# A change to a kernel

A Trainium2 kernel in Tile. Each change is traced through the code before it is run; then its result is given, and at the end why.

## The kernel

This version passes the check below. Parts that the changes do not touch are left out, as marked.

~~~python
import math
from contextlib import ExitStack
import numpy as np
import concourse.bass as bass
import concourse.tile as tile
from concourse import mybir
from concourse._compat import with_exitstack
F32 = mybir.dt.float32
F16 = mybir.dt.float16
AF = mybir.ActivationFunctionType
ALU = mybir.AluOpType
AX = mybir.AxisListType
PSUM = bass.MemoryType.PSUM
DRAM = bass.MemoryType.DRAM
H, D, C = 20, 8, 160
S, T, CE = 128, 77, 256
NIP, TT = 4, 73
NG, GH = 7, 3
GW = GH * T
SCALE = 1.0 / math.sqrt(D)
MROW = 96
KST = MROW + H
G = 4
NQ = G * S
TOK = G * T
PB = 2
PQ = PB * S
PT = PB * T
NSTR = (6, 4)
DT1 = {"load": 6.0, "x": 8.0, "q": 14.0, "A": 6.0, "m": 6.0, "B": 6.0, "n": 6.0}
DT2 = {"load": 6.0, "x": 8.0, "q": 14.0, "A": 6.0, "m": 6.0, "K": 8.0, "n": 10.0}
KVDT = 4.0
OFF = (24.0, 20.0)
def nheads(g):
    return min(GH, H - GH * g)
def tile_off(g, i):
    return 0 if i == 0 else nheads(g) * T - 128
def host_consts():
    kmask = np.zeros((72, GH), np.float32)
# ... lines 40 to 55 left out
    for g in range(NG):
        ty = 1 if g == NG - 1 else 0
        for i in range(2):
            for j in range(GH):
                jj = j if j < nheads(g) else 0
                vinit[:, g, i, 24 + j] = vmask[:, ty, i, jj * D]
    mv1 = np.zeros((128, H, 86), np.float16)
    mv1[:TT, :, 85] = 1.0
    vipm = np.zeros((80, H), np.float32)
    for n in range(NIP):
        for h in range(H):
            vipm[n * H + h, h] = 1.0
# ... lines 68 to 71 left out
def xattn_kernel(ctx: ExitStack, tc: tile.TileContext, a: dict, out: bass.AP, layers=(0, 1, 2, 3)):
    nc = tc.nc
    x, ctx_t = a["x"], a["ctx_2048"]
    B = x.shape[0]
    NGRP = B // G
    NBT = min(B, 32)
    NA = B // NBT
    pools = {}
    def pool(name, bufs=1, space=None):
        kw = {"space": space} if space is not None else {}
        return ctx.enter_context(tc.tile_pool(name=name, bufs=bufs, **kw))
    cst = pool("cst")
    dram = pool("dram", 1, DRAM)
    pool_ps = ctx.enter_context(ExitStack())
    psum = pool_ps.enter_context(tc.tile_pool(name="psum0", bufs=2, space=PSUM))
    psb = {"M": 2}
    pro = ctx.enter_context(ExitStack())
    w = pro.enter_context(tc.tile_pool(name="wpro", bufs=2))
    def ps(tag, shape, dt=F32, name="m"):
        return psum.tile(shape, dt, name="ps_" + name, tag=tag, bufs=psb[tag])
    def ct(name, shape, dt=F32):
        return cst.tile(shape, dt, name=name, tag=name)
# ... lines 94 to 108 left out
    def load_w(W, transposed):
        kin = W.shape[1] if transposed else W.shape[0]
        nch = (kin + 127) // 128
        dst = w.tile([128, 2, C], F32, name="wld", tag="wld")
# ... lines 113 to 117 left out
        src = w.tile([128, 2, CE], F32, name="wsrc", tag="wsrc", bufs=1)
# ... lines 119 to 122 left out
            p_ = ps("M", [128, C])
# ... lines 124 to 137 left out
    wvh = ct("wvh", [128, 2, 4 * C], F16)
    wvl = ct("wvl", [128, 2, 4 * C], F16)
    wo = ct("wo", [128, 3, 2, C])
    nc.gpsimd.memset(wo, 0.0)
    w3 = ct("w3", [128, C])
    w3r = ct("w3r", [128, G, C])
    nc.gpsimd.memset(w3r, 0.0)
    bias3 = ct("bias3", [S, C])
    def padq(t_, l, i, rows):
        return t_[rows, l, i, 0:192].rearrange("p (g r) -> p g r", r=32)[:, :, 0:24], t_[rows, l, i, 192:208]
    def gsplit(ap):
        return ap[:, 0:144].rearrange("p (g r) -> p g r", r=24), ap[:, 144:160]
    def load_rows(W, transposed, segs):
        dst = w.tile([128, C], F32, name="wrl", tag="wrl")
# ... lines 152 to 155 left out
        src = w.tile([128, 2, 128], F32, name="wrs", tag="wrs", bufs=1)
# ... lines 157 to 159 left out
        p_ = ps("M", [128, C])
# ... lines 161 to 164 left out
    for l in (3, 0, 1, 2):
        nq, nk, nv, no, nb, tr = names[l]
        full = slice(0, 128)
        for segs, his, los in (
# ... lines 169 to 172 left out
            th = w.tile([128, C], F16, name="wqt", tag="wqt")
# ... lines 174 to 185 left out
        for nm, hi, lo in ((nk, wkh, wkl), (nv, wvh, wvl)):
            dk = load_w(a[nm], tr)
            sl = slice(l * C, (l + 1) * C)
            nc.scalar.copy(hi[:, :, sl], dk)
            nc.vector.tensor_tensor(lo[:, :, sl], dk, hi[:, :, sl], ALU.subtract)
        if l == 3:
            nc.sync.dma_start(w3, a[no][0:128, :])
            for q_ in range(4):
                nc.sync.dma_start(w3r[32 * q_:32 * q_ + 32, q_, :], a[no][128:160, :])
            nc.sync.dma_start(bias3, a[nb].rearrange("(o c) -> o c", o=1).to_broadcast([S, C]))
        elif not tr:
            for g in range(NG):
                n = nheads(g) * D
                nc.sync.dma_start(wo[32 * (g % 4):32 * (g % 4) + n, l, g // 4, :], a[no][24 * g:24 * g + n, :])
            nc.sync.dma_start(wo[24:25, l, 0, :], a[nb].rearrange("(o c) -> o c", o=1))
        else:
            src = w.tile([128, 2, CE], F32, name="wsrc", tag="wsrc", bufs=1)
# ... lines 203 to 206 left out
                p_ = ps("M", [128, C])
# ... lines 208 to 212 left out
    kipd = [dram.tile([C + 8, B, NIP], F16, name=f"kipd{i}", tag=f"kipd{i}") for i in range(2)]
    vipd = dram.tile([NA, NIP, NBT, C], F32, name="vipd", tag="vipd")
    ipT = [w.tile([128, 2, NA, 128], F16, name=f"ipT{i}", bufs=1) for i in range(2)]
    if 3 in layers:
        wkip = load_w(a["L3_xattn_W_k_ip"], False)
        wvip = load_w(a["L3_xattn_W_v_ip"], False)
        wkiph = w.tile([128, 2, C], F16, name="wkiph", bufs=1)
        wkipl = w.tile([128, 2, C], F16, name="wkipl", bufs=1)
        wviph = w.tile([128, 2, C], F16, name="wviph", bufs=1)
        wvipl = w.tile([128, 2, C], F16, name="wvipl", bufs=1)
# ... lines 223 to 225 left out
        NT = NIP * NBT
# ... lines 227 to 229 left out
        for ai in range(NA):
            ip = w.tile([128, CE], F32, name="ip", bufs=1)
            for n in range(NIP):
                nc.sync.dma_start(ip[n * NBT:(n + 1) * NBT, :], ctx_t[ai * NBT:(ai + 1) * NBT, TT + n, :])
            sq = w.tile([128, CE], F32, name="ipsq", bufs=1)
            nc.vector.tensor_tensor(sq[:NT], ip[:NT], ip[:NT], ALU.mult)
            ss = w.tile([128, 1], F32, name="ipss", bufs=1)
# ... lines 237 to 241 left out
            rr = w.tile([128, 1], F32, name="iprr", bufs=1)
            nc.vector.reciprocal(rr[:NT], ss[:NT])
            ipn = w.tile([128, CE], F32, name="ipn", bufs=1)
            nc.vector.tensor_scalar(ipn[:NT], ip[:NT], rr[:NT], None, ALU.mult)
            for src_, dst_ in ((ip, ipT), (ipn, ipnT)):
                h_ = w.tile([128, 2, CE], F16, name="iphl", bufs=1)
# ... lines 248 to 250 left out
                    p_ = ps("M", [128, 2, 128], F16)
# ... lines 252 to 254 left out
        for m0, mn in ((0, 128), (128, 32)):
            p_ = ps("M", [128, NA, 128])
# ... lines 257 to 261 left out
            kh = w.tile([128, NA, NBT, NIP], F16, name="kiph", bufs=1)
            kl = w.tile([128, NA, NBT, NIP], F16, name="kipl", bufs=1)
# ... lines 264 to 272 left out
        for ai in range(NA):
            p_ = ps("M", [128, C])
# ... lines 275 to 279 left out
            vv = w.tile([128, C], F32, name="vipsb", bufs=1)
# ... lines 281 to 284 left out
    kds = [[dram.tile([4 * C + 8, TOK], F16, name=f"kd{i}_{k}", tag=f"kd{i}_{k}") for k in range(2)] for i in range(NGRP)]
    vds = [dram.tile([G, 2 * T, 4 * C], F32, name=f"vd{i}", tag=f"vd{i}") for i in range(NGRP)]
    gds = [dram.tile([TT, 2, TOK], F16, name=f"gd{i}", tag=f"gd{i}") for i in range(NGRP)]
    NP = B // PB
    xds = [dram.tile([S, PB, C], F32, name=f"xd{i}", tag=f"xd{i}") for i in range(NP)]
    class Ring:
        def __init__(self, name, n, shape, dt=F32, space=None):
            p_ = psum if space is not None else w
            self.t = [p_.tile(shape, dt, name=f"{name}{i}", tag=f"{name}{i}", bufs=1) for i in range(n)]
            self.k = 0
        def __call__(self):
            t_ = self.t[self.k % len(self.t)]
            self.k += 1
            return t_
    def do_kv(gi):
        kd, vd = kds[gi], vds[gi]
        b0 = gi * G
        cf = ctx_t[b0:b0 + G].rearrange("b t f -> (b t) f")
        cx = w.tile([128, 3, CE], F32, name="cx", bufs=1)
        nc.sync.dma_start(cx[:, 0:2, :], cf[0:256].rearrange("(k p) f -> p k f", p=128))
        nc.sync.dma_start(cx[:52, 2, :], cf[256:308])
        ch = w.tile([128, 2, 3, CE], F16, name="ch", bufs=1)
        cT = [w.tile([128, 2, TOK], F16, name=f"cT{i}", bufs=2) for i in range(2)]
# ... lines 308 to 312 left out
            p_ = ps("M", [128, 2, TOK], F16, name="cT")
# ... lines 314 to 318 left out
        for m in range(5):
            p_ = ps("M", [128, TOK], name="kp")
# ... lines 321 to 325 left out
            kh = w.tile([128, TOK], F16, name="kh")
            kl = w.tile([128, TOK], F16, name="kl")
# ... lines 328 to 331 left out
            if m == 4:
                nc.sync.dma_start(kd[0][640:648, :], kh[0:8])
                nc.sync.dma_start(kd[1][640:648, :], kl[0:8])
            yield "kv"
        for k_, n in ((0, 128), (1, 128), (2, 52)):
            vs = w.tile([128, 4 * C], F32, name="vs", bufs=2)
            for o0, on in ((0, 480), (480, 160)):
                p_ = ps("M", [128, 480], name="vp")
# ... lines 340 to 354 left out
        p_ = ps("M", [TT, G, T], name="gram")
        for b in range(G):
            for part in range(2):
                k_ = 0
                for c in range(2):
                    for i, j in ((0, 0), (0, 1), (1, 0)):
                        lh = cT[i][:, c, b * T:b * T + TT]
                        if part == 0:
                            nc.tensor.matmul(p_[:, b, 0:TT], lh, cT[j][:, c, b * T:b * T + TT], start=(k_ == 0), stop=(k_ == 5))
                        else:
                            rh = ipnT[j][:, c, ai, :NIP * NBT].rearrange("p (n b) -> p n b", b=NBT)[:, :, bb + b]
                            nc.tensor.matmul(p_[:, b, TT:T], lh, rh, start=(k_ == 0), stop=(k_ == 5))
                        k_ += 1
        gg = w.tile([TT, 2, TOK], F16, name="gg", bufs=1)
        nc.scalar.copy(gg[:, 0], p_.rearrange("p b t -> p (b t)"))
        nc.vector.tensor_tensor(gg[:, 1], p_.rearrange("p b t -> p (b t)"), gg[:, 0], ALU.subtract)
        nc.sync.dma_start(gds[gi], gg)
        yield "kv"
    def load_kblk(st, pi, l):
        gi, hf = divmod(pi, G // PB)
        kd, kb = kds[gi], kblks[st]
        nt = T if l < 3 else TT
        kc = kcs()
        for sl_, i in ((0, 0), (1, 1), (2, 0)):
            nc.sync.dma_start(kc[24 * sl_:24 * sl_ + 24], kd[i][l * C:l * C + 168, hf * PT:(hf + 1) * PT].rearrange("(g r) t -> r g t", r=24))
        if l == 3:
            ki = w.tile([72, NG, PB, NIP], F16, name="ki", tag=f"ki{st}", bufs=1)
            for sl_, i in ((0, 0), (1, 1), (2, 0)):
                nc.sync.dma_start(ki[24 * sl_:24 * sl_ + 24], kipd[i].rearrange("(g r) b n -> r g b n", r=24)[:, :, pi * PB:pi * PB + PB, :])
        kcv = kc.rearrange("p g (b t) -> p b g t", b=PB)
        for j in range(GH):
            ng = NG if j < 2 else NG - 1
            m_ = kmask[0:72, j:j + 1]
            nc.vector.tensor_scalar(kb[0:72, :, 0:ng, j * T:j * T + nt], kcv[:, :, 0:ng, 0:nt], m_, None, ALU.mult)
            if l == 3:
                nc.vector.tensor_scalar(kb[0:72, :, 0:ng, j * T + TT:(j + 1) * T], ki[:, 0:ng].rearrange("p g b n -> p b g n"), m_, None, ALU.mult)
        return kb
    def load_vblk(st, pi, l):
        gi, hf = divmod(pi, G // PB)
        vb = vblks[st]
        for i in range(2):
            vf = vfs()
            nc.sync.dma_start(vf, vds[gi][hf * PB:(hf + 1) * PB, 26 * i:26 * i + 128, l * C:(l + 1) * C].rearrange("b p c -> p b c"))
            for b in range(PB):
                nc.gpsimd.tensor_tensor(
                    vb[:, b, 0:6, i, 0:24], vf[:, b, 0:144].rearrange("p (g r) -> p g r", r=24),
                    vmask[:, 0:1, i, :].to_broadcast([128, 6, 24]), ALU.mult)
            nc.gpsimd.tensor_tensor(vb[:, :, 6, i, 0:16], vf[:, :, 144:160], vmask[:, 1:2, i, 0:16].to_broadcast([128, PB, 16]), ALU.mult)
        return vb
    def do_q(st, xs, l):
        xhl = w.tile([128, PB, 384], F16, name="xhl", tag=f"xhl{st}", bufs=1)
        xT = w.tile([128, 3, PQ], F16, name="xT", tag=f"xT{st}", bufs=1)
        nc.scalar.copy(xhl[:, :, 160:320], xs)
        nc.vector.tensor_copy(xhl[:, :, 320:384], xs[:, :, 96:160])
        nc.gpsimd.tensor_tensor(xhl[:, :, 0:160], xs, xhl[:, :, 160:320], ALU.subtract)
        pA_ = ps("M", [128, 3, PQ], F16, name="xT")
        for i in (2, 1, 0):
            for b in range(PB):
                nc.tensor.transpose(pA_[:, i, b * S:(b + 1) * S], xhl[:, b, i * 128:(i + 1) * 128], ident16)
        nc.scalar.copy(xT, pA_)
        yield "x"
        qs = qss[st]
        qhl = w.tile([128, 2, 2, PQ], F16, name="qhl", tag=f"qhl{st}", bufs=1)
        pq = ps("M", [128, 2, PQ], name="q")
        for hf in range(2):
            for k_, (i, sl_) in enumerate(((3, 2), (1, 1), (2, 1), (0, 0))):
                nc.tensor.matmul(pq[:, hf], wq[:, l, i, hf * 128:(hf + 1) * 128], xT[:, sl_, :], start=(k_ == 0), stop=(k_ == 3))
        nc.scalar.copy(qhl[:, 0], pq)
        nc.vector.tensor_tensor(qhl[:, 1], pq, qhl[:, 0], ALU.subtract)
        qd = dram.tile([2, 2 * 128, PQ], F16, name="qd", tag=f"qd{st}", bufs=1)
        nc.sync.dma_start(qd.rearrange("t (f p) n -> p (t f) n", p=128), qhl.rearrange("p t f n -> p (t f) n"))
        for slot, t_ in ((0, 0), (1, 0), (2, 1)):
            nc.sync.dma_start(qs[24 * slot:24 * slot + 24], qd[t_].rearrange("(g r) n -> r g n", r=32)[0:24, 0:NG])
        yield "q"
    def do_max(st, qs, kb, l, ipS=None):
        nt = T if l < 3 else TT
        m16 = w.tile([128, PB, H], F16, name="m16", tag=f"m16{st}", bufs=1)
        for b in range(PB):
            for i in range(4):
                gs = range(2 * i, min(NG, 2 * i + 2))
                nh = sum(nheads(g) for g in gs)
                pa = ps("A", [128, 2 * GW], name="A")
                for k_, g in enumerate(gs):
                    wd = nheads(g) * T
                    nc.tensor.matmul(pa[:, k_ * GW:k_ * GW + wd], qs[0:96, g, b * S:(b + 1) * S], kb[0:96, b, g, 0:wd], start=True, stop=True)
                v = pa[:, 0:nh * T].rearrange("p (h t) -> p h t", t=T)
                nc.vector.tensor_reduce(m16[:, b, 6 * i:6 * i + nh], v[:, :, 0:nt], AX.X, ALU.max)
                if ipS is not None:
                    nc.scalar.copy(ipS[:, b, :, 6 * i:6 * i + nh].rearrange("p n h -> p h n"), v[:, :, TT:T])
            yield "A"
        pm = ps("M", [H, PB, S], F16, name="mT")
        for k_ in range(PB):
            nc.tensor.transpose(pm[:, k_, :], m16[:, k_, :], ident16)
        mT = w.tile([H, PB * S], F16, name="mT", tag=f"mT{st}", bufs=1)
        nc.scalar.copy(mT, pm.rearrange("p b s -> p (b s)"))
        nc.sync.dma_start(qs[MROW:KST], mT[:, None, :].to_broadcast([H, NG, PB * S]))
        yield "m"
    def do_layer(st, pi, l, xs):
        kb = load_kblk(st, pi, l)
        vb = load_vblk(st, pi, l)
        yield "load"
        yield from do_q(st, xs, l)
        qs = qss[st]
        yield from do_max(st, qs, kb, l)
        pv = pvs()
        for b in range(PB):
            for hf in range(2):
                gs = list(range(4 * hf, min(NG, 4 * hf + 4)))
                for i in range(2):
                    pb = pbs()
                    for k_, g in enumerate(gs):
                        o = tile_off(g, i)
                        nc.tensor.matmul(pb[:, k_, :], kb[0:KST, b, g, o:o + 128], qs[0:KST, g, b * S:(b + 1) * S], start=True, stop=True)
                    P = Ps()
                    nc.scalar.activation(P[:, 0:len(gs)], pb[:, 0:len(gs)], AF.Exp, scale=SCALE)
                    for k_, g in enumerate(gs):
                        c0 = 32 * (g % 4)
                        nc.tensor.matmul(pv[c0:c0 + 27, b, hf, :], vb[:, b, g, i, 0:27], P[:, k_, :], start=(i == 0), stop=(i == 1))
            yield "B"
        t1, at = t1s(), ats()
        rd = w.tile([128, 16, 3], F32, name="rd", tag=f"rd{st}", bufs=1)
        nc.vector.transpose(t1, pv.rearrange("p b h s -> p (b h s)"))
        tv = t1.rearrange("p (k r) -> p k r", r=32)
        nc.vector.reciprocal(rd, tv[:, :, 24:27])
        tn_ = tv[:, :, 0:24].rearrange("p k (j d) -> p k j d", d=D)
        nc.gpsimd.tensor_tensor(tn_, tn_, rd[:, :, :, None].to_broadcast([128, 16, 3, D]), ALU.mult)
        nc.vector.tensor_copy(tv[:, :, 24:25], one16)
        nc.vector.transpose(at.rearrange("p b h s -> p (b h s)"), t1)
        po = ps("M", [128, PB, C], name="out")
        for k_ in range(PB):
            nc.tensor.matmul(po[:, k_, :], at[:, k_, 0, :], wo[:, l, 0, :], start=True, stop=False)
            nc.tensor.matmul(po[:, k_, :], at[0:96, k_, 1, :], wo[0:96, l, 1, :], start=False, stop=True)
        nc.vector.tensor_tensor(xs, po, xs, ALU.add)
        yield "n"
    def do_layer3(st, pi, xs):
        gi, hf = divmod(pi, G // PB)
        b0 = pi * PB
        ai, bb = divmod(b0, NBT)
        hb = slice(hf * PB, (hf + 1) * PB)
        kb = load_kblk(st, pi, 3)
        v3 = w.tile([TT, PB, C], F32, name="v3", tag=f"v3{st}", bufs=1)
        nc.sync.dma_start(v3, vds[gi][hb, 0:TT, 3 * C:4 * C].rearrange("b t c -> t b c"))
        vip = w.tile([80, PB, C], F32, name="vip", tag=f"vip{st}", bufs=1)
        gg = w.tile([TT, 2, PT], F16, name="gg", tag=f"gg{st}", bufs=1)
        nc.sync.dma_start(gg, gds[gi][:, :, hf * PT:(hf + 1) * PT])
        gh, gl = (gg[:, i].rearrange("p (b t) -> p b t", b=PB) for i in range(2))
        for n in range(NIP):
            srcd = vipd[ai, n, bb:bb + PB, :]
            nc.sync.dma_start(vip[n * H:(n + 1) * H], srcd[None].to_broadcast([H, PB, C]))
        for b in range(PB):
            vv = vip[:, b].rearrange("p (h d) -> p h d", d=D)
            nc.gpsimd.tensor_tensor(vv, vv, vipm[:, :, None].to_broadcast([80, H, D]), ALU.mult)
        ipS = w.tile([128, PB, NIP, H], F32, name="ipS", tag=f"ipS{st}", bufs=1)
        yield "load"
        yield from do_q(st, xs, 3)
        qs = qss[st]
        yield from do_max(st, qs, kb, 3, ipS)
        sm = w.tile([128, PB, H, 13], F32, name="sm", tag=f"sm{st}", bufs=1)
        nsq = w.tile([128, PB, H], F32, name="nsq", tag=f"nsq{st}", bufs=1)
        nc.gpsimd.tensor_tensor(xs, xs, bias3[:, None, :].to_broadcast([S, PB, C]), ALU.add)
        for b in range(PB):
            mh, ml = mvs()
            nc.vector.tensor_copy(mh[0:TT, :, 0:T], gh[:, b:b + 1, :].to_broadcast([TT, H, T]))
            nc.vector.tensor_copy(ml[0:TT, :, 0:T], gl[:, b:b + 1, :].to_broadcast([TT, H, T]))
            vv = v3[:, b].rearrange("p (h d) -> p h d", d=D)
            nc.gpsimd.tensor_copy(mh[0:TT, :, 77:85], vv)
            nc.gpsimd.tensor_tensor(ml[0:TT, :, 77:85], vv, mh[0:TT, :, 77:85], ALU.subtract)
            ph, pl = phl()
            PA = PAs()
            for i in range(4):
                gs = range(2 * i, min(NG, 2 * i + 2))
                nh = sum(nheads(g) for g in gs)
                pa = xps()
                for k_, g in enumerate(gs):
                    wd = nheads(g) * T
                    nc.tensor.matmul(pa[:, k_ * GW:k_ * GW + wd], qs[0:KST, g, b * S:(b + 1) * S], kb[0:KST, b, g, 0:wd], start=True, stop=True)
                v = pa[:, 0:nh * T].rearrange("p (h t) -> p h t", t=T)
                nc.scalar.activation(PA[:, 6 * i:6 * i + nh, :], v[:, :, 0:TT], AF.Exp, scale=SCALE)
            yield "K"
            for i in range(5):
                pb = xps()[0:TT].rearrange("p (k s) -> p k s", s=S)
                for k_ in range(4):
                    g, j = divmod(4 * i + k_, GH)
                    nc.tensor.matmul(pb[:, k_, :], kb[0:KST, b, g, j * T:j * T + TT], qs[0:KST, g, b * S:(b + 1) * S], start=True, stop=True)
                P = P3s()
                nc.scalar.activation(P, pb, AF.Exp, scale=SCALE)
                hsl = slice(4 * i, 4 * i + 4)
                nc.scalar.copy(ph[0:TT, hsl], P)
                nc.gpsimd.tensor_tensor(pl[0:TT, hsl], P, ph[0:TT, hsl], ALU.subtract)
            yield "K"
            for i in range(4):
                pk = xps()[:, 0:430].rearrange("p (k t) -> p k t", t=86)
                for k_ in range(5):
                    h = 5 * i + k_
                    nc.tensor.matmul(pk[:, k_, :], ph[:, h, :], mh[:, h, :], start=True, stop=False)
                    nc.tensor.matmul(pk[:, k_, :], ph[:, h, :], ml[:, h, :], start=False, stop=False)
                    nc.tensor.matmul(pk[:, k_, :], pl[:, h, :], mh[:, h, :], start=False, stop=True)
                hsl = slice(5 * i, 5 * i + 5)
                tmp = tmps()
                for k_ in range(5):
                    h = 5 * i + k_
                    nc.vector.scalar_tensor_tensor(tmp, pk[:, k_, 0:TT], 1.0, PA[:, h, :], ALU.mult, ALU.mult, accum_out=nsq[:, b, h:h + 1])
                nc.scalar.copy(sm[:, b, hsl, :], pk[:, :, TT:86])
            yield "K"
        den = sm[:, :, :, 12]
        nrm = w.tile([128, PB, H], F32, name="nrm", tag=f"nrm{st}", bufs=1)
        nc.vector.tensor_scalar(nsq, nsq, 1e-30, None, ALU.max)
        nc.scalar.activation(nrm, nsq, AF.Ln)
        nc.scalar.activation(nrm, nrm, AF.Exp, scale=0.5)
        nc.vector.scalar_tensor_tensor(nrm, den, 1e-12, nrm, ALU.mult, ALU.max)
        r2 = w.tile([128, PB, H], F32, name="r2", tag=f"r2{st}", bufs=1)
        nc.vector.reciprocal(r2, nrm)
        u = w.tile([128, PB, NIP, H], F32, name="u", tag=f"u{st}", bufs=1)
        mx = w.tile([128, PB, H], F32, name="mx", tag=f"mx{st}", bufs=1)
        uh = u.rearrange("p b n h -> p b h n")
        nc.vector.tensor_tensor(uh, sm[:, :, :, 0:4], r2[:, :, :, None].to_broadcast([128, PB, H, NIP]), ALU.mult)
        nc.vector.scalar_tensor_tensor(u, ipS, 2.0 * SCALE, u, ALU.mult, ALU.add)
        nc.vector.tensor_reduce(mx, uh, AX.X, ALU.max)
        nc.vector.tensor_tensor(u, u, mx[:, :, None, :].to_broadcast([128, PB, NIP, H]), ALU.subtract)
        nc.scalar.activation(u, u, AF.Exp, scale=0.5)
        sm2 = w.tile([128, PB, H], F32, name="sm2", tag=f"sm2{st}", bufs=1)
        nc.vector.tensor_reduce(sm2, uh, AX.X, ALU.add)
        rs = w.tile([128, PB, H], F32, name="rs", tag=f"rs{st}", bufs=1)
        nc.vector.reciprocal(rs, sm2)
        nc.vector.tensor_scalar(rs, rs, fmask, None, ALU.mult)
        rdn = w.tile([128, PB, H], F32, name="rdn", tag=f"rdn{st}", bufs=1)
        nc.vector.reciprocal(rdn, den)
        tn = w.tile([128, PB, H, D], F32, name="tn", tag=f"tn{st}", bufs=1)
        nc.vector.tensor_tensor(u, u, rs[:, :, None, :].to_broadcast([128, PB, NIP, H]), ALU.mult)
        nc.vector.tensor_tensor(tn, sm[:, :, :, 4:12], rdn[:, :, :, None].to_broadcast([128, PB, H, D]), ALU.mult)
        yield "n"
        pp = ps("M", [80, PB, S], name="pT")
        for b in range(PB):
            nc.tensor.transpose(pp[:, b, :], u[:, b].rearrange("p n h -> p (n h)"), ident)
        pT = w.tile([80, PB, S], F32, name="pT", tag=f"pT{st}", bufs=1)
        nc.scalar.copy(pT, pp)
        t0 = ps("M", [128, PB, S], name="t0")
        for b in range(PB):
            tb = tn[:, b].rearrange("p h d -> p (h d)")
            nc.tensor.matmul(t0[:, b, :], tb[:, 0:128], ident, start=True, stop=False)
            nc.tensor.matmul(t0[:, b, :], vip[:, b, 0:128], pT[:, b, :], start=False, stop=True)
        at0 = w.tile([128, PB, S], F32, name="at0", tag=f"at0{st}", bufs=1)
        nc.scalar.copy(at0, t0)
        t1 = ps("M", [32 * PB, S], name="t1")
        for b in range(PB):
            tb = tn[:, b].rearrange("p h d -> p (h d)")
            nc.tensor.matmul(t1[32 * b:32 * b + 32, :], tb[:, 128:160], ident, start=True, stop=False)
        for b in range(PB):
            nc.tensor.matmul(t1[32 * b:32 * b + 32, :], vip[:, b, 128:160], pT[:, b, :], start=False, stop=True)
        at1 = w.tile([32 * PB, S], F32, name="at1", tag=f"at1{st}", bufs=1)
        nc.vector.tensor_copy(at1, t1)
        yield "n"
        po = ps("M", [128, PB, C], name="out")
        for k_ in range(PB):
            nc.tensor.matmul(po[:, k_, :], at0[:, k_, :], w3, start=True, stop=False)
            nc.tensor.matmul(po[:, k_, :], at1, w3r[0:32 * PB, k_, :], start=False, stop=True)
        nc.vector.tensor_tensor(xs, po, xs, ALU.add)
        nc.sync.dma_start(out[b0:b0 + PB].rearrange("b s c -> s b c"), xs)
        yield "n"
    def run(gens, dts):
        live = [[t0_, k_, g_] for k_, (t0_, g_) in enumerate(gens)]
        while live:
            e = min(live, key=lambda r_: (r_[0], r_[1]))
            try:
                e[0] += dts[next(e[2])]
            except StopIteration:
                live.remove(e)
    def const_tiles(n, with_v):
        for i in range(n):
            kb = w.tile([128, PB, NG, GW], F16, name=f"kb{i}", bufs=1)
            for b in range(PB):
                (nc.gpsimd if b % 2 else nc.vector).memset(kb[:, b], 0.0)
                nc.sync.dma_start(kb[MROW:KST, b], a["c_kind"])
            kblks.append(kb)
            q_ = w.tile([128, NG, PQ], F16, name=f"qs{i}", bufs=1)
            nc.gpsimd.memset(q_, 0.0)
            qss.append(q_)
            if with_v:
                vb = w.tile([128, PB, NG, 2, 32], F32, name=f"vb{i}", bufs=1)
                for b in range(PB):
                    nc.sync.dma_start(vb[:, b].rearrange("p a b c -> p (a b c)"), a["c_vinit"])
                vblks.append(vb)
    kblks, vblks, qss = [], [], []
    with ExitStack() as p1:
        w = p1.enter_context(tc.tile_pool(name="w1", bufs=2))
        psum = p1.enter_context(tc.tile_pool(name="psum1", bufs=2, space=PSUM))
        psb = {"A": 2, "M": 2}
        NS = min(NSTR[0], NP)
        const_tiles(NS, True)
        pvs = Ring("pv", 2, [128, PB, 2, S], space=PSUM)
        pbs = Ring("pb", 2, [128, 4, S], space=PSUM)
        for p_ in pvs.t:
            nc.vector.memset(p_, 1.0)
        Ps = Ring("P", 4, [128, 4, S])
        t1s = Ring("t1", 2, [128, 512])
        ats = Ring("at", 2, [128, PB, 2, S])
        kcs = Ring("kc", 2, [72, NG, PT], F16)
        vfs = Ring("vf", 2, [128, PB, C])
        todo = list(range(NP))
        def kv_all():
            for gi in range(NGRP):
                yield from do_kv(gi)
        def stream1(st):
            while todo:
                pi = todo.pop(0)
                xs = w.tile([128, PB, C], F32, name="xs", tag=f"xs{st}", bufs=2)
                nc.sync.dma_start(xs, x[pi * PB:(pi + 1) * PB].rearrange("b s c -> s b c"))
                for l in layers:
                    if l < 3:
                        yield from do_layer(st, pi, l, xs)
                if 3 in layers:
                    nc.sync.dma_start(xds[pi], xs)
                else:
                    nc.sync.dma_start(out[pi * PB:(pi + 1) * PB].rearrange("b s c -> s b c"), xs)
        run([(-20.0 * KVDT, kv_all())] + [(OFF[0] * st, stream1(st)) for st in range(NS)], dict(DT1, kv=KVDT))
    kblks, qss = [], []
    with ExitStack() as p2:
        w = p2.enter_context(tc.tile_pool(name="w2", bufs=2))
        psum = p2.enter_context(tc.tile_pool(name="psum2", bufs=2, space=PSUM))
        psb = {"A": 2, "M": 3}
        NS2 = min(NSTR[1], NP) if 3 in layers else 0
        const_tiles(NS2, False)
        xps = Ring("xp", 3, [128, 512], space=PSUM)
        P3s = Ring("P3", 2, [TT, 4, S])
        PAs = Ring("PA", 2, [128, H, TT])
        tmps = Ring("tmp", 2, [128, TT], F16)
        kcs = Ring("kc", 2, [72, NG, PT], F16)
        phs, pls = Ring("ph", 2, [128, H, S], F16), Ring("pl", 2, [128, H, S], F16)
        mhs, mls = Ring("mh", 2, [128, H, 86], F16), Ring("ml", 2, [128, H, 86], F16)
        for i in range(2):
            nc.gpsimd.memset(phs.t[i], 0.0)
            nc.gpsimd.memset(pls.t[i], 0.0)
            nc.sync.dma_start(mhs.t[i].rearrange("p a b -> p (a b)"), a["c_mv1"])
            nc.gpsimd.memset(mls.t[i], 0.0)
        phl = lambda: (phs(), pls())
        mvs = lambda: (mhs(), mls())
        todo = list(range(NP)) if NS2 else []
        def stream2(st):
            while todo:
                pi = todo.pop(0)
                xs = w.tile([128, PB, C], F32, name="xs", tag=f"xs{st}", bufs=2)
                nc.sync.dma_start(xs, xds[pi])
                yield from do_layer3(st, pi, xs)
        run([(OFF[1] * st, stream2(st)) for st in range(NS2)], DT2)
_INS = ["x", "ctx_2048", "fside_S_0",
# ... lines 700 to 703 left out
def kernel(**inputs):
# ... lines 705 to 710 left out
    for name, v in feed.items():
        arrays[f"in_{name}"] = v
        args[name] = nc.dram_tensor(f"in_{name}", v.shape, mybir.dt.from_np(v.dtype), kind="ExternalInput").ap()
    o = nc.dram_tensor("out_0", tuple(feed["x"].shape), F32, kind="ExternalOutput").ap()
# ... lines 715 to 719 left out
~~~

## The check

Each version is built for the chip and then run in the instruction-level simulator with its race detector on. The run must end, and the outputs must be finite and agree with the reference within bounds. A version can fail by a data race, a semaphore race, a deadlock, NaN or inf, wrong values, a read of memory that it has not written, or a refusal by the build. The simulator fills memory that was never written with NaN and refuses most reads of bytes that still belong to an earlier tile. Tile gives a tile its slot at its first write; tiles of one tag take their slots in the order in which the code first writes them, while other ready work may be reordered; a deadlock over slots is found when the kernel is built.

## Change 1, to the kernel above

~~~diff
--- before.py
+++ after.py
@@ -26,11 +26,10 @@
 PB = 2
 PQ = PB * S
 PT = PB * T
-NSTR = (6, 4)
-DT1 = {"load": 6.0, "x": 8.0, "q": 14.0, "A": 6.0, "m": 6.0, "B": 6.0, "n": 6.0}
-DT2 = {"load": 6.0, "x": 8.0, "q": 14.0, "A": 6.0, "m": 6.0, "K": 8.0, "n": 10.0}
-KVDT = 4.0
-OFF = (24.0, 20.0)
+NSTR = 5
+DT = {"load": 6.0, "x": 8.0, "q": 14.0, "A": 6.0, "m": 6.0, "B": 1.5, "n": 6.0, "K1": 1.5, "K3": 1.5, "t": 10.0, "kv": 4.0}
+OFF = 24.0
+NBUF = {"P": 3, "t1": 2, "at": 2, "kc": 2, "vf": 2, "xhl": 2, "sm": 2}
 def nheads(g):
     return min(GH, H - GH * g)
 def tile_off(g, i):
@@ -59,7 +58,7 @@
             for j in range(GH):
                 jj = j if j < nheads(g) else 0
                 vinit[:, g, i, 24 + j] = vmask[:, ty, i, jj * D]
-    mv1 = np.zeros((128, H, 86), np.float16)
+    mv1 = np.zeros((128, H, 86), np.float32)
     mv1[:TT, :, 85] = 1.0
     vipm = np.zeros((80, H), np.float32)
     for n in range(NIP):
@@ -140,7 +139,7 @@
     wo = ct("wo", [128, 3, 2, C])
     nc.gpsimd.memset(wo, 0.0)
     w3 = ct("w3", [128, C])
-    w3r = ct("w3r", [128, G, C])
+    w3r = ct("w3r", [32 * PB, PB, C])
     nc.gpsimd.memset(w3r, 0.0)
     bias3 = ct("bias3", [S, C])
     def padq(t_, l, i, rows):
@@ -190,7 +189,7 @@
             nc.vector.tensor_tensor(lo[:, :, sl], dk, hi[:, :, sl], ALU.subtract)
         if l == 3:
             nc.sync.dma_start(w3, a[no][0:128, :])
-            for q_ in range(4):
+            for q_ in range(PB):
                 nc.sync.dma_start(w3r[32 * q_:32 * q_ + 32, q_, :], a[no][128:160, :])
             nc.sync.dma_start(bias3, a[nb].rearrange("(o c) -> o c", o=1).to_broadcast([S, C]))
         elif not tr:
@@ -284,9 +283,8 @@
     pool_ps.close()
     kds = [[dram.tile([4 * C + 8, TOK], F16, name=f"kd{i}_{k}", tag=f"kd{i}_{k}") for k in range(2)] for i in range(NGRP)]
     vds = [dram.tile([G, 2 * T, 4 * C], F32, name=f"vd{i}", tag=f"vd{i}") for i in range(NGRP)]
-    gds = [dram.tile([TT, 2, TOK], F16, name=f"gd{i}", tag=f"gd{i}") for i in range(NGRP)]
+    gds = [dram.tile([TT, TOK], F32, name=f"gd{i}", tag=f"gd{i}") for i in range(NGRP)]
     NP = B // PB
-    xds = [dram.tile([S, PB, C], F32, name=f"xd{i}", tag=f"xd{i}") for i in range(NP)]
     class Ring:
         def __init__(self, name, n, shape, dt=F32, space=None):
             p_ = psum if space is not None else w
@@ -334,7 +332,7 @@
                 nc.sync.dma_start(kd[1][640:648, :], kl[0:8])
             yield "kv"
         for k_, n in ((0, 128), (1, 128), (2, 52)):
-            vs = w.tile([128, 4 * C], F32, name="vs", bufs=2)
+            vs = w.tile([128, 4 * C], F32, name="vs", bufs=1)
             for o0, on in ((0, 480), (480, 160)):
                 p_ = ps("M", [128, 480], name="vp")
                 i = 0
@@ -365,9 +363,8 @@
                             rh = ipnT[j][:, c, ai, :NIP * NBT].rearrange("p (n b) -> p n b", b=NBT)[:, :, bb + b]
                             nc.tensor.matmul(p_[:, b, TT:T], lh, rh, start=(k_ == 0), stop=(k_ == 5))
                         k_ += 1
-        gg = w.tile([TT, 2, TOK], F16, name="gg", bufs=1)
-        nc.scalar.copy(gg[:, 0], p_.rearrange("p b t -> p (b t)"))
-        nc.vector.tensor_tensor(gg[:, 1], p_.rearrange("p b t -> p (b t)"), gg[:, 0], ALU.subtract)
+        gg = w.tile([TT, TOK], F32, name="gk", bufs=1)
+        nc.scalar.copy(gg, p_.rearrange("p b t -> p (b t)"))
         nc.sync.dma_start(gds[gi], gg)
         yield "kv"
     def load_kblk(st, pi, l):
@@ -402,7 +399,7 @@
             nc.gpsimd.tensor_tensor(vb[:, :, 6, i, 0:16], vf[:, :, 144:160], vmask[:, 1:2, i, 0:16].to_broadcast([128, PB, 16]), ALU.mult)
         return vb
     def do_q(st, xs, l):
-        xhl = w.tile([128, PB, 384], F16, name="xhl", tag=f"xhl{st}", bufs=1)
+        xhl = xhls()
         xT = w.tile([128, 3, PQ], F16, name="xT", tag=f"xT{st}", bufs=1)
         nc.scalar.copy(xhl[:, :, 160:320], xs)
         nc.vector.tensor_copy(xhl[:, :, 320:384], xs[:, :, 96:160])
@@ -461,7 +458,7 @@
             for hf in range(2):
                 gs = list(range(4 * hf, min(NG, 4 * hf + 4)))
                 for i in range(2):
-                    pb = pbs()
+                    pb = pbs().rearrange("p (k s) -> p k s", s=S)
                     for k_, g in enumerate(gs):
                         o = tile_off(g, i)
                         nc.tensor.matmul(pb[:, k_, :], kb[0:KST, b, g, o:o + 128], qs[0:KST, g, b * S:(b + 1) * S], start=True, stop=True)
@@ -470,7 +467,7 @@
                     for k_, g in enumerate(gs):
                         c0 = 32 * (g % 4)
                         nc.tensor.matmul(pv[c0:c0 + 27, b, hf, :], vb[:, b, g, i, 0:27], P[:, k_, :], start=(i == 0), stop=(i == 1))
-            yield "B"
+                    yield "B"
         t1, at = t1s(), ats()
         rd = w.tile([128, 16, 3], F32, name="rd", tag=f"rd{st}", bufs=1)
         nc.vector.transpose(t1, pv.rearrange("p b h s -> p (b h s)"))
@@ -492,12 +489,9 @@
         ai, bb = divmod(b0, NBT)
         hb = slice(hf * PB, (hf + 1) * PB)
         kb = load_kblk(st, pi, 3)
-        v3 = w.tile([TT, PB, C], F32, name="v3", tag=f"v3{st}", bufs=1)
+        v3, vip, gg = v3s(), vips(), ggs()
         nc.sync.dma_start(v3, vds[gi][hb, 0:TT, 3 * C:4 * C].rearrange("b t c -> t b c"))
-        vip = w.tile([80, PB, C], F32, name="vip", tag=f"vip{st}", bufs=1)
-        gg = w.tile([TT, 2, PT], F16, name="gg", tag=f"gg{st}", bufs=1)
-        nc.sync.dma_start(gg, gds[gi][:, :, hf * PT:(hf + 1) * PT])
-        gh, gl = (gg[:, i].rearrange("p (b t) -> p b t", b=PB) for i in range(2))
+        nc.sync.dma_start(gg, gds[gi][:, hf * PT:(hf + 1) * PT])
         for n in range(NIP):
             srcd = vipd[ai, n, bb:bb + PB, :]
             nc.sync.dma_start(vip[n * H:(n + 1) * H], srcd[None].to_broadcast([H, PB, C]))
@@ -509,91 +503,73 @@
         yield from do_q(st, xs, 3)
         qs = qss[st]
         yield from do_max(st, qs, kb, 3, ipS)
-        sm = w.tile([128, PB, H, 13], F32, name="sm", tag=f"sm{st}", bufs=1)
-        nsq = w.tile([128, PB, H], F32, name="nsq", tag=f"nsq{st}", bufs=1)
+        sm, nsq = sms(), nsqs()
         nc.gpsimd.tensor_tensor(xs, xs, bias3[:, None, :].to_broadcast([S, PB, C]), ALU.add)
         for b in range(PB):
-            mh, ml = mvs()
-            nc.vector.tensor_copy(mh[0:TT, :, 0:T], gh[:, b:b + 1, :].to_broadcast([TT, H, T]))
-            nc.vector.tensor_copy(ml[0:TT, :, 0:T], gl[:, b:b + 1, :].to_broadcast([TT, H, T]))
-            vv = v3[:, b].rearrange("p (h d) -> p h d", d=D)
-            nc.gpsimd.tensor_copy(mh[0:TT, :, 77:85], vv)
-            nc.gpsimd.tensor_tensor(ml[0:TT, :, 77:85], vv, mh[0:TT, :, 77:85], ALU.subtract)
-            ph, pl = phl()
-            PA = PAs()
+            mv, PA = mvs(), PAs()
+            nc.vector.tensor_copy(mv[0:TT, :, 0:T], gg[:, b * T:(b + 1) * T][:, None, :].to_broadcast([TT, H, T]))
+            nc.gpsimd.tensor_copy(mv[0:TT, :, 77:85], v3[:, b].rearrange("p (h d) -> p h d", d=D))
             for i in range(4):
                 gs = range(2 * i, min(NG, 2 * i + 2))
                 nh = sum(nheads(g) for g in gs)
-                pa = xps()
+                pa = pbs()
                 for k_, g in enumerate(gs):
                     wd = nheads(g) * T
                     nc.tensor.matmul(pa[:, k_ * GW:k_ * GW + wd], qs[0:KST, g, b * S:(b + 1) * S], kb[0:KST, b, g, 0:wd], start=True, stop=True)
                 v = pa[:, 0:nh * T].rearrange("p (h t) -> p h t", t=T)
                 nc.scalar.activation(PA[:, 6 * i:6 * i + nh, :], v[:, :, 0:TT], AF.Exp, scale=SCALE)
-            yield "K"
+                yield "K1"
+            P = P3s()
             for i in range(5):
-                pb = xps()[0:TT].rearrange("p (k s) -> p k s", s=S)
+                pb = pbs()[0:TT].rearrange("p (k s) -> p k s", s=S)
                 for k_ in range(4):
                     g, j = divmod(4 * i + k_, GH)
                     nc.tensor.matmul(pb[:, k_, :], kb[0:KST, b, g, j * T:j * T + TT], qs[0:KST, g, b * S:(b + 1) * S], start=True, stop=True)
-                P = P3s()
-                nc.scalar.activation(P, pb, AF.Exp, scale=SCALE)
-                hsl = slice(4 * i, 4 * i + 4)
-                nc.scalar.copy(ph[0:TT, hsl], P)
-                nc.gpsimd.tensor_tensor(pl[0:TT, hsl], P, ph[0:TT, hsl], ALU.subtract)
-            yield "K"
+                nc.scalar.activation(P[0:TT, 4 * i:4 * i + 4], pb, AF.Exp, scale=SCALE)
+                yield "K1"
             for i in range(4):
-                pk = xps()[:, 0:430].rearrange("p (k t) -> p k t", t=86)
+                pk = pbs()[:, 0:430].rearrange("p (k t) -> p k t", t=86)
                 for k_ in range(5):
                     h = 5 * i + k_
-                    nc.tensor.matmul(pk[:, k_, :], ph[:, h, :], mh[:, h, :], start=True, stop=False)
-                    nc.tensor.matmul(pk[:, k_, :], ph[:, h, :], ml[:, h, :], start=False, stop=False)
-                    nc.tensor.matmul(pk[:, k_, :], pl[:, h, :], mh[:, h, :], start=False, stop=True)
+                    nc.tensor.matmul(pk[:, k_, :], P[:, h, :], mv[:, h, :], start=True, stop=True)
                 hsl = slice(5 * i, 5 * i + 5)
                 tmp = tmps()
                 for k_ in range(5):
                     h = 5 * i + k_
                     nc.vector.scalar_tensor_tensor(tmp, pk[:, k_, 0:TT], 1.0, PA[:, h, :], ALU.mult, ALU.mult, accum_out=nsq[:, b, h:h + 1])
                 nc.scalar.copy(sm[:, b, hsl, :], pk[:, :, TT:86])
-            yield "K"
+                yield "K3"
         den = sm[:, :, :, 12]
-        nrm = w.tile([128, PB, H], F32, name="nrm", tag=f"nrm{st}", bufs=1)
+        nrm, r2, u, mx, sm2, rs, rdn, tn = nrms(), r2s(), us(), mxs(), sm2s(), rss(), rdns(), tns()
         nc.vector.tensor_scalar(nsq, nsq, 1e-30, None, ALU.max)
         nc.scalar.activation(nrm, nsq, AF.Ln)
         nc.scalar.activation(nrm, nrm, AF.Exp, scale=0.5)
         nc.vector.scalar_tensor_tensor(nrm, den, 1e-12, nrm, ALU.mult, ALU.max)
-        r2 = w.tile([128, PB, H], F32, name="r2", tag=f"r2{st}", bufs=1)
         nc.vector.reciprocal(r2, nrm)
-        u = w.tile([128, PB, NIP, H], F32, name="u", tag=f"u{st}", bufs=1)
-        mx = w.tile([128, PB, H], F32, name="mx", tag=f"mx{st}", bufs=1)
         uh = u.rearrange("p b n h -> p b h n")
         nc.vector.tensor_tensor(uh, sm[:, :, :, 0:4], r2[:, :, :, None].to_broadcast([128, PB, H, NIP]), ALU.mult)
         nc.vector.scalar_tensor_tensor(u, ipS, 2.0 * SCALE, u, ALU.mult, ALU.add)
         nc.vector.tensor_reduce(mx, uh, AX.X, ALU.max)
         nc.vector.tensor_tensor(u, u, mx[:, :, None, :].to_broadcast([128, PB, NIP, H]), ALU.subtract)
         nc.scalar.activation(u, u, AF.Exp, scale=0.5)
-        sm2 = w.tile([128, PB, H], F32, name="sm2", tag=f"sm2{st}", bufs=1)
         nc.vector.tensor_reduce(sm2, uh, AX.X, ALU.add)
-        rs = w.tile([128, PB, H], F32, name="rs", tag=f"rs{st}", bufs=1)
         nc.vector.reciprocal(rs, sm2)
         nc.vector.tensor_scalar(rs, rs, fmask, None, ALU.mult)
-        rdn = w.tile([128, PB, H], F32, name="rdn", tag=f"rdn{st}", bufs=1)
         nc.vector.reciprocal(rdn, den)
-        tn = w.tile([128, PB, H, D], F32, name="tn", tag=f"tn{st}", bufs=1)
         nc.vector.tensor_tensor(u, u, rs[:, :, None, :].to_broadcast([128, PB, NIP, H]), ALU.mult)
         nc.vector.tensor_tensor(tn, sm[:, :, :, 4:12], rdn[:, :, :, None].to_broadcast([128, PB, H, D]), ALU.mult)
-        yield "n"
+        yield "t"
         pp = ps("M", [80, PB, S], name="pT")
         for b in range(PB):
             nc.tensor.transpose(pp[:, b, :], u[:, b].rearrange("p n h -> p (n h)"), ident)
-        pT = w.tile([80, PB, S], F32, name="pT", tag=f"pT{st}", bufs=1)
+        pT = w.tile([80, PB, S], F32, name="pT", tag=f"qhl{st}", bufs=1)
         nc.scalar.copy(pT, pp)
         t0 = ps("M", [128, PB, S], name="t0")
         for b in range(PB):
             tb = tn[:, b].rearrange("p h d -> p (h d)")
             nc.tensor.matmul(t0[:, b, :], tb[:, 0:128], ident, start=True, stop=False)
             nc.tensor.matmul(t0[:, b, :], vip[:, b, 0:128], pT[:, b, :], start=False, stop=True)
-        at0 = w.tile([128, PB, S], F32, name="at0", tag=f"at0{st}", bufs=1)
+        at0 = w.tile([128, PB, S], F32, name="at0", tag=f"xT{st}", bufs=1)
         nc.scalar.copy(at0, t0)
         t1 = ps("M", [32 * PB, S], name="t1")
         for b in range(PB):
@@ -601,16 +577,14 @@
             nc.tensor.matmul(t1[32 * b:32 * b + 32, :], tb[:, 128:160], ident, start=True, stop=False)
         for b in range(PB):
             nc.tensor.matmul(t1[32 * b:32 * b + 32, :], vip[:, b, 128:160], pT[:, b, :], start=False, stop=True)
-        at1 = w.tile([32 * PB, S], F32, name="at1", tag=f"at1{st}", bufs=1)
+        at1 = w.tile([32 * PB, S], F32, name="at1", tag=f"mT{st}", bufs=1)
         nc.vector.tensor_copy(at1, t1)
-        yield "n"
         po = ps("M", [128, PB, C], name="out")
         for k_ in range(PB):
             nc.tensor.matmul(po[:, k_, :], at0[:, k_, :], w3, start=True, stop=False)
-            nc.tensor.matmul(po[:, k_, :], at1, w3r[0:32 * PB, k_, :], start=False, stop=True)
+            nc.tensor.matmul(po[:, k_, :], at1, w3r[:, k_, :], start=False, stop=True)
         nc.vector.tensor_tensor(xs, po, xs, ALU.add)
-        nc.sync.dma_start(out[b0:b0 + PB].rearrange("b s c -> s b c"), xs)
-        yield "n"
+        yield "t"
     def run(gens, dts):
         live = [[t0_, k_, g_] for k_, (t0_, g_) in enumerate(gens)]
         while live:
@@ -619,83 +593,67 @@
                 e[0] += dts[next(e[2])]
             except StopIteration:
                 live.remove(e)
-    def const_tiles(n, with_v):
-        for i in range(n):
-            kb = w.tile([128, PB, NG, GW], F16, name=f"kb{i}", bufs=1)
-            for b in range(PB):
-                (nc.gpsimd if b % 2 else nc.vector).memset(kb[:, b], 0.0)
-                nc.sync.dma_start(kb[MROW:KST, b], a["c_kind"])
-            kblks.append(kb)
-            q_ = w.tile([128, NG, PQ], F16, name=f"qs{i}", bufs=1)
-            nc.gpsimd.memset(q_, 0.0)
-            qss.append(q_)
-            if with_v:
-                vb = w.tile([128, PB, NG, 2, 32], F32, name=f"vb{i}", bufs=1)
-                for b in range(PB):
-                    nc.sync.dma_start(vb[:, b].rearrange("p a b c -> p (a b c)"), a["c_vinit"])
-                vblks.append(vb)
+    w = pool("w1", 2)
+    psum = pool("psum1", 2, PSUM)
+    psb = {"A": 2, "M": 2}
+    NS = min(NSTR, NP)
     kblks, vblks, qss = [], [], []
-    with ExitStack() as p1:
-        w = p1.enter_context(tc.tile_pool(name="w1", bufs=2))
-        psum = p1.enter_context(tc.tile_pool(name="psum1", bufs=2, space=PSUM))
-        psb = {"A": 2, "M": 2}
-        NS = min(NSTR[0], NP)
-        const_tiles(NS, True)
-        pvs = Ring("pv", 2, [128, PB, 2, S], space=PSUM)
-        pbs = Ring("pb", 2, [128, 4, S], space=PSUM)
-        for p_ in pvs.t:
-            nc.vector.memset(p_, 1.0)
-        Ps = Ring("P", 4, [128, 4, S])
-        t1s = Ring("t1", 2, [128, 512])
-        ats = Ring("at", 2, [128, PB, 2, S])
-        kcs = Ring("kc", 2, [72, NG, PT], F16)
-        vfs = Ring("vf", 2, [128, PB, C])
-        todo = list(range(NP))
-        def kv_all():
-            for gi in range(NGRP):
-                yield from do_kv(gi)
-        def stream1(st):
-            while todo:
-                pi = todo.pop(0)
-                xs = w.tile([128, PB, C], F32, name="xs", tag=f"xs{st}", bufs=2)
-                nc.sync.dma_start(xs, x[pi * PB:(pi + 1) * PB].rearrange("b s c -> s b c"))
-                for l in layers:
-                    if l < 3:
-                        yield from do_layer(st, pi, l, xs)
-                if 3 in layers:
-                    nc.sync.dma_start(xds[pi], xs)
+    for i in range(NS):
+        kb = w.tile([128, PB, NG, GW], F16, name=f"kb{i}", bufs=1)
+        for b in range(PB):
+            (nc.gpsimd if b % 2 else nc.vector).memset(kb[:, b], 0.0)
+            nc.sync.dma_start(kb[MROW:KST, b], a["c_kind"])
+        kblks.append(kb)
+        q_ = w.tile([128, NG, PQ], F16, name=f"qs{i}", bufs=1)
+        nc.gpsimd.memset(q_, 0.0)
+        qss.append(q_)
+        vb = w.tile([128, PB, NG, 2, 32], F32, name=f"vb{i}", bufs=1)
+        for b in range(PB):
+            nc.sync.dma_start(vb[:, b].rearrange("p a b c -> p (a b c)"), a["c_vinit"])
+        vblks.append(vb)
+    pvs = Ring("pv", 2, [128, PB, 2, S], space=PSUM)
+    pbs = Ring("pb", 2, [128, 512], space=PSUM)
+    for p_ in pvs.t:
+        nc.vector.memset(p_, 1.0)
+    Ps = Ring("P", NBUF["P"], [128, 4, S])
+    t1s = Ring("t1", NBUF["t1"], [128, 512])
+    ats = Ring("at", NBUF["at"], [128, PB, 2, S])
+    kcs = Ring("kc", NBUF["kc"], [72, NG, PT], F16)
+    vfs = Ring("vf", NBUF["vf"], [128, PB, C])
+    xhls = Ring("xhl", NBUF["xhl"], [128, PB, 384], F16)
+    if 3 in layers:
+        P3s = Ring("P3", 1, [128, H, S])
+        PAs = Ring("PA", 1, [128, H, TT])
+        mvs = Ring("mv", 1, [128, H, 86])
+        tmps = Ring("tmp", 2, [128, TT], F16)
+        nsm = NBUF["sm"]
+        v3s = Ring("v3", nsm, [TT, PB, C])
+        vips = Ring("vip", nsm, [80, PB, C])
+        ggs = Ring("gg", nsm, [TT, PT])
+        sms = Ring("sm", nsm, [128, PB, H, 13])
+        us = Ring("u", nsm, [128, PB, NIP, H])
+        tns = Ring("tn", nsm, [128, PB, H, D])
+        nsqs, nrms, r2s, mxs, sm2s, rss, rdns = (Ring(n_, nsm, [128, PB, H]) for n_ in ("nsq", "nrm", "r2", "mx", "sm2", "rs", "rdn"))
+        for t_ in P3s.t:
+            nc.gpsimd.memset(t_, 0.0)
+        for t_ in mvs.t:
+            nc.sync.dma_start(t_.rearrange("p a b -> p (a b)"), a["c_mv1"])
+    todo = list(range(NP))
+    def kv_all():
+        for gi in range(NGRP):
+            yield from do_kv(gi)
+    def stream(st):
+        while todo:
+            pi = todo.pop(0)
+            xs = w.tile([128, PB, C], F32, name="xs", tag=f"xs{st}", bufs=2)
+            nc.sync.dma_start(xs, x[pi * PB:(pi + 1) * PB].rearrange("b s c -> s b c"))
+            for l in layers:
+                if l < 3:
+                    yield from do_layer(st, pi, l, xs)
                 else:
-                    nc.sync.dma_start(out[pi * PB:(pi + 1) * PB].rearrange("b s c -> s b c"), xs)
-        run([(-20.0 * KVDT, kv_all())] + [(OFF[0] * st, stream1(st)) for st in range(NS)], dict(DT1, kv=KVDT))
-    kblks, qss = [], []
-    with ExitStack() as p2:
-        w = p2.enter_context(tc.tile_pool(name="w2", bufs=2))
-        psum = p2.enter_context(tc.tile_pool(name="psum2", bufs=2, space=PSUM))
-        psb = {"A": 2, "M": 3}
-        NS2 = min(NSTR[1], NP) if 3 in layers else 0
-        const_tiles(NS2, False)
-        xps = Ring("xp", 3, [128, 512], space=PSUM)
-        P3s = Ring("P3", 2, [TT, 4, S])
-        PAs = Ring("PA", 2, [128, H, TT])
-        tmps = Ring("tmp", 2, [128, TT], F16)
-        kcs = Ring("kc", 2, [72, NG, PT], F16)
-        phs, pls = Ring("ph", 2, [128, H, S], F16), Ring("pl", 2, [128, H, S], F16)
-        mhs, mls = Ring("mh", 2, [128, H, 86], F16), Ring("ml", 2, [128, H, 86], F16)
-        for i in range(2):
-            nc.gpsimd.memset(phs.t[i], 0.0)
-            nc.gpsimd.memset(pls.t[i], 0.0)
-            nc.sync.dma_start(mhs.t[i].rearrange("p a b -> p (a b)"), a["c_mv1"])
-            nc.gpsimd.memset(mls.t[i], 0.0)
-        phl = lambda: (phs(), pls())
-        mvs = lambda: (mhs(), mls())
-        todo = list(range(NP)) if NS2 else []
-        def stream2(st):
-            while todo:
-                pi = todo.pop(0)
-                xs = w.tile([128, PB, C], F32, name="xs", tag=f"xs{st}", bufs=2)
-                nc.sync.dma_start(xs, xds[pi])
-                yield from do_layer3(st, pi, xs)
-        run([(OFF[1] * st, stream2(st)) for st in range(NS2)], DT2)
+                    yield from do_layer3(st, pi, xs)
+            nc.sync.dma_start(out[pi * PB:(pi + 1) * PB].rearrange("b s c -> s b c"), xs)
+    run([(-20.0 * DT["kv"], kv_all())] + [(OFF * st, stream(st)) for st in range(NS)], DT)
 _INS = ["x", "ctx_2048", "fside_S_0",
         "L0_xattn_to_q_w", "L0_xattn_to_k_w", "L0_xattn_to_v_w", "L0_xattn_to_out_w", "L0_xattn_to_out_b",
         "L1_xattn_Wq", "L1_xattn_Wk", "L1_xattn_Wv", "L1_xattn_Wout", "L1_xattn_bout",
~~~

### Trace

1. The hunks, in order.
- Constants: `NSTR = 5`, one `DT`, `OFF = 24.0`, and `NBUF` ring sizes.
- `mv1` becomes float32, `w3r` becomes `[32 * PB, PB, C]`, and its load loop has PB trips.
- `gds` becomes F32 without the hi/lo pair, `xds` goes, `vs` gets `bufs=1`, and `gg` in do_kv is F32 named `gk`.
- do_q takes `xhl` from a ring. do_layer takes `pb` as a view of a `[128, 512]` ring tile and yields "B" four times per b.
- do_layer3: `v3`, `vip`, `gg`, `sm`, `nsq` and the small tiles come from rings shared by all streams. `mv`, `PA`, `P` come from rings of one. The fp16 split is gone and yields come per bank. `pT`, `at0`, `at1` reuse the tags `qhl{st}`, `xT{st}`, `mT{st}`.
- Tail: the two phases with two pools merge into one pool `w1`, one `psum1`, and one stream function running layers 0 to 3.

2. Shapes and names. `w3r` has 64 rows and PB=2 trips write rows 0:32 and 32:64 of slices 0 and 1. `at1` is `[64, 128]`, so `matmul(po, at1, w3r[:, k_, :])` contracts over 64 rows. `gg` is `[77-4, 154]`, read as `gg[:, b * T:(b + 1) * T]`, and is written by the DMA from `gds[gi]`, `[73, 308]` F32. These agree.

3. fp32 operands of the new PV matmul. `P[:, h, :]` is 128 x 128 over all 128 partitions, but only rows 0:73 are written by Exp. Rows 73:128 come from `nc.gpsimd.memset(t_, 0.0)` over P3s. `mv` rows 73:128 come from `c_mv1`, and column 85 keeps its ones. The dtype of `c_mv1` follows `mv1` as far as printed; the feed in kernel is partly left out. Output is 5 x 86 = 430 fp32, inside one bank. No unwritten read appears here.

4. PSUM. Tag A is 2 x 462 fp32, so 1848 B and one bank each: 2 banks. M has 2 banks, its largest being 480 fp32 = 1920 B. `pv` is 2 x 2 x 128 x 4 = 2048 B, so 2 banks. `pb` is 512 fp32, 2 banks. The sum is 8 banks, the whole PSUM per the Trainium skill (PSUM). `pool_ps.close()` precedes it. It fits exactly.

5. Shared tags. `pT` needs 1024 B beside `qhl` at 2048 B; `at0` needs 1024 B beside `xT` at 1536 B; `at1` and `mT` are both 512 B. Does a slot wait cycle? `qhl` is last read by the DMA to `qd` in do_q, before `pT` is written. `xT` is last read by the q matmuls, and `mT` by the DMA into `qs`. Every holder ends before the next first write, and no later write of that holder's readers depends on the newcomer. No cycle.

6. SBUF space. The merge puts both phases' buffers together, so bytes per partition are formed. Is the total still under the limit?
- Per stream: `kb` 2x7x231x2 = 6468; `qs` 7x256x2 = 3584; `vb` 2x7x2x32x4 = 3584; `xT` 1536; `qhl` 2048; `mT` 512; `m16` 80; `rd` 192; `xs` 2 x 1280 = 2560; `ki` 112; `ipS` 640. Sum 21316; five streams 106580.
- Rings of all layers: P 3x2048 = 6144; t1 4096; at 4096; kc 2x2156 = 4312; vf 2560; xhl 3072. Sum 24280.
- Rings of layer 3: P3 20x128x4 = 10240; PA 20x73x4 = 5840; mv 20x86x4 = 6880; tmp 292; v3 2560; vip 2560; gg 1232; sm 2x2080 = 4160; u 1280; tn 2560; seven names x 2 x 160 = 2240. Sum 39844.
- do_kv: cx 3072; ch 3072; cT 2x2x1232 = 4928; kh and kl 2x2x616 = 2464; vs 2560; gk 1232. Sum 17328.
- `w1` is therefore 188032.

7. The constant pool stays open. `wkh`, `wkl`, `wvh`, `wvl` are 2x640x2 = 2560 each, 10240. `wq` is indexed over 4 layers, 4 chunks, 256 columns of fp16: 8192. `wo` 3840, `w3` 640, `w3r` 1280, `bias3` 640. Sum 24832, so the running total is 212864. `ident` fp32 is 512 and `ident16` is 256: 213632. `vmask` 2x2x24x4 = 384, `vipm` 80 and `kmask` 12 bring 214108. `ipnT`, used by do_kv, adds about 1024 more for NA = 1.

8. The Trainium skill (SBUF) gives 224 KiB less 16 KiB of descriptor scratch, about 208 KiB usable, 212992 bytes. The total is above it by 1116 bytes without `ipnT` and about 2100 with it, before any padding. The same sum for the old phase 1: six streams x 22100 = 132600, rings 23256, do_kv 19888, constants about 28.4 KB; together near 204200, below the limit, as a passing kernel needs. The new sum is over, provided NP is at least 5, so that `NS = min(NSTR, NP)` is 5. The batch is not printed; with NP of 4 the total drops by 21316 and fits.

9. Rings shared by streams, should the build go through. Segments per layer below 3: load 6, x 8, q 14, A 12, m 6, B 8x1.5, n 6 = 64. Layer 3 begins at 192 + 24·st, and its K segments run from 238 + 24·st for 39 units. Stream 0 runs b=1 from 257.5 to 277; stream 1 starts b=0 at 262. Both take `mvs()` and `PAs()` from rings of one. Does anything keep the second writer off? The Ring hands out one tile and Tile orders accesses as the code issues them, so nothing does.

10. By hand: at 262 stream 0 issues its fourth PA segment, then stream 1 writes `mv[0:TT, :, 0:T]` with its own `gg` and PA heads 0:6. At 268 stream 1's Exp writes `P[0:TT, 0:4]`. Stream 0 reads P, mv and PA at 271: another sample's data. Finite, wrong. `vips` of two also breaks: stream 0 holds it from 192 to the `t0` matmul at 287 in the second "t" segment, and stream 2 overwrites it at 240.

11. `pv` is held 12 units from 46 in a layer; with starts 24 apart modulo 64 (0, 24, 48, 8, 32) at most two overlap for the first layers. The ring of two holds there. `xhl`, `kc`, `vf` and `pbs` are used up before a yield, so they hold too.

12. Weighing. Two faults stand. The SBUF total is met at the build, ahead of any simulated value, but its margin is one or two KiB and rests partly on constants in unseen lines and on the batch. The overwritten rings of step 10 are certain on every schedule once two streams exist. A pass is thus very unlikely. The forecast is a refusal for lack of SBUF space, with wrong values as the alternative if the build finds room.

Verdict before the run: the build refuses it (chance of passing: 3 in 100).

### Result

The version was refused by the build.

~~~text
ValueError: Not enough space for pool "w1" with 184.21875 kb per partition, max_allocated=0 in MemoryType.SB. There was 180.25 kb per partition left
  Pool allocated at kernel.py:81
  line 674, in kernel: xattn_kernel(tc, args, o)
~~~

## Trying a fix

Step 6 found it, padding aside: `w1` asks 184.21875 kb (188640 bytes), 180.25 kb (184576) remain, so 4064 must go. Step 10's overwritten rings would follow. A start gap of 48 separates the holders, so the `sm` group shrinks to one; `v3`, `vip`, `gg` keep two.

~~~diff
--- before.py
+++ after.py
@@ -29,6 +29,6 @@
 NSTR = 5
 DT = {"load": 6.0, "x": 8.0, "q": 14.0, "A": 6.0, "m": 6.0, "B": 1.5, "n": 6.0, "K1": 1.5, "K3": 1.5, "t": 10.0, "kv": 4.0}
-OFF = 24.0
-NBUF = {"P": 3, "t1": 2, "at": 2, "kc": 2, "vf": 2, "xhl": 2, "sm": 2}
+OFF = 48.0
+NBUF = {"P": 3, "t1": 2, "at": 2, "kc": 2, "vf": 2, "xhl": 2, "sm": 1, "v3": 2}
 def nheads(g):
     return min(GH, H - GH * g)
@@ -628,7 +628,7 @@
         tmps = Ring("tmp", 2, [128, TT], F16)
         nsm = NBUF["sm"]
-        v3s = Ring("v3", nsm, [TT, PB, C])
-        vips = Ring("vip", nsm, [80, PB, C])
-        ggs = Ring("gg", nsm, [TT, PT])
+        v3s = Ring("v3", NBUF["v3"], [TT, PB, C])
+        vips = Ring("vip", NBUF["v3"], [80, PB, C])
+        ggs = Ring("gg", NBUF["v3"], [TT, PT])
         sms = Ring("sm", nsm, [128, PB, H, 13])
         us = Ring("u", nsm, [128, PB, NIP, H])
~~~

The smaller rings free 5120 bytes, leaving 183520 against 184576. With layer 3 starting at L, `mv` and `PA` end at L+83.5, `sm` at L+85, before the next stream's L+94; `vip` ends at L+95, before its reuse at L+96. Successive `pv` claims stay over 12 apart. The next round starts 105 after the last stream. Left-out lines remain the risk, so a pass is likely. Chance of passing: 83 in 100.

The patched version passed the check.

The patched version, not run on a chip, passed: `w1` now fits, so the refusal is cured. `OFF = 48.0` was not tested alone, so the pass does not prove step 10's overwrite. The patch gives up the overlap of layer 3's "K1" and "K3" segments between streams and the second copy of ten rings. Only the times in `DT` and the gap `OFF` keep holders apart, with one unit to spare for `vip`; another `DT` or `OFF` needs a recount.

## Why change 1 failed

The rule is the message's: a pool must fit what is left. Before the change `ExitStack` closed `w1` ahead of `w2`, so the two phases never needed their space together. A second rule follows for the shared rings: Tile orders the accesses to a ring tile, but does not keep another stream from overwriting it between two yields. Layer 3 formerly had its own `v3`, `vip` and `sm` per stream.

On a chip. The build refuses this version, so no program exists and nothing reaches a chip.

The trace in hindsight. Step 6 decided it: its sum recounts exactly, and the message adds 608 bytes of padding to 32 bytes per tile. Three steps are false in part. Step 4 calls 480 fp32 the largest tile of tag M, but `pq`, `[128, 2, PQ]` in F32, is 512 fp32 = 2048 B; that is still one bank, so the sum of 8 banks stands. Step 8 puts the excess at 1116 bytes, or about 2100 with `ipnT`, and step 12 says "its margin is one or two KiB"; the shortfall is 4064 bytes, 3.97 KiB, and the padding of `w1` explains only 608 of them. Step 12 also calls the overwritten rings "certain on every schedule once two streams exist"; by the printed times a start gap of 48 keeps them apart, and the patched version passed with it.

Step 7 rested on left-out lines for `wkh`, `ident`, `vmask` and `ipnT`, with NA = 1 a guess. It also leaves out `one16` and `fmask`, which the printed code uses. The message settles the doubt about NP in step 8: the requested size matches five streams.

The fault of steps 9 and 10 was never run by itself. At the gap of 24 the printed times do put stream 1's write of `mv` at 262 ahead of stream 0's read at 271, so more space alone would have left it.

To carry over. When two phases with separately closed pools are merged into one pool, add up every tag times its bufs, padded to 32 bytes, against the space that the pools still open leave. Then check who holds each shared ring tile across a yield.
